# Moving the recurrent state update of the chunked attention stage from the Vector engine to PSUM accumulation on the tensor engine, with reordered engine steps and a trimmed last chunk

A Trainium2 kernel in raw Bass, reviewed for correctness before it was run.

## The reference

~~~python
import numpy as np
import jax
import jax.numpy as jnp
def _softmax(x, axis=-1):
    return jax.nn.softmax(x, axis=axis)
def _gelu(x):
    return jax.nn.gelu(x, approximate=True)
def _silu(x):
    return jax.nn.silu(x)
def _sigmoid(x):
    return jax.nn.sigmoid(x)
def _layernorm(x, axis=-1, eps=1e-05):
    m = jnp.mean(x, axis=axis, keepdims=True)
    v = jnp.var(x, axis=axis, keepdims=True)
    return (x - m) / jnp.sqrt(v + eps)
def _scatter_add(tgt, idx, src, axis=0):
    return tgt.at[idx].add(src)
def _segment_sum(src, seg, n):
    return jax.ops.segment_sum(src, seg, n)
kernel_name = 'mk_seq_preln_d1_jaxref_r4_c6da50'
def setup_inputs(seed: int=0):
    np.random.seed(seed)
    _w = jnp.asarray
    def _L0_attn_setup():
        import jax, jax.numpy as jnp
        import numpy as np
        B, T, D = (4, 1024, 256)
        HD = 64
        H = D // HD
        C = 64
        key = jax.random.key(seed)
        k1, k2, k3 = jax.random.split(key, 3)
        out = jax.random.normal(k1, (B, T, D), jnp.float32)
        W_write = jax.random.normal(k2, (D, D), jnp.float32) * 0.03
        W_read = jax.random.normal(k3, (D, D), jnp.float32) * 0.03
        decay = jnp.full((H,), 4.6, jnp.float32)
        log_alpha = jnp.log(jnp.full((H,), 0.03, jnp.float32))
        return {'out': out, 'W_write': W_write, 'W_read': W_read, 'decay': decay, 'log_alpha': log_alpha}
    _L0_attn_in = _L0_attn_setup()
    def _L0_ffn_setup():
        import jax, jax.numpy as jnp
        import numpy as np
        NUM_EXPERTS = 8
        TOP_K = 2
        key = jax.random.key(seed)
        ks = jax.random.split(key, 6)
        B, S, D, F = (2, 512, 256, 1024)
        E = NUM_EXPERTS
        sd = 1.0 / np.sqrt(D)
        sf = 1.0 / np.sqrt(F)
        return {'x': jax.random.normal(ks[0], (B, S, D), dtype=jnp.float32), 'gate_w': jax.random.normal(ks[1], (E, D), dtype=jnp.float32) * sd, 'w1': jax.random.uniform(ks[2], (F, E, D), dtype=jnp.float32, minval=-sd, maxval=sd), 'b1': jax.random.uniform(ks[3], (E, F), dtype=jnp.float32, minval=-sd, maxval=sd), 'w2': jax.random.uniform(ks[4], (D, E, F), dtype=jnp.float32, minval=-sf, maxval=sf), 'b2': jax.random.uniform(ks[5], (E, D), dtype=jnp.float32, minval=-sf, maxval=sf)}
    _L0_ffn_in = _L0_ffn_setup()
    _d = {'L0_attn_out': _L0_attn_in['out'], 'L0_attn_W_write': _L0_attn_in['W_write'], 'L0_attn_W_read': _L0_attn_in['W_read'], 'L0_attn_decay': _L0_attn_in['decay'], 'L0_attn_log_alpha': _L0_attn_in['log_alpha'], 'L0_ffn_gate_w': _L0_ffn_in['gate_w'], 'L0_ffn_w1': _L0_ffn_in['w1'], 'L0_ffn_b1': _L0_ffn_in['b1'], 'L0_ffn_w2': _L0_ffn_in['w2'], 'L0_ffn_b2': _L0_ffn_in['b2']}
    _x0 = _d['L0_attn_out']
    _d['L0_attn_out'] = jax.random.normal(jax.random.fold_in(jax.random.key(seed), 1), (2, 2048, 256), dtype=_x0.dtype)
    del _x0
    return _d
def reference(L0_attn_out, L0_attn_W_write, L0_attn_W_read, L0_attn_decay, L0_attn_log_alpha, L0_ffn_gate_w, L0_ffn_w1, L0_ffn_b1, L0_ffn_w2, L0_ffn_b2):
    def _L0_attn_ref(out, W_write, W_read, decay, log_alpha):
        import jax, jax.numpy as jnp
        import numpy as np
        B, T, D = (4, 1024, 256)
        HD = 64
        H = D // HD
        C = 64
        Bb, Tt, Dd = out.shape
        d, Hh, Cc = (HD, D // HD, C)
        out32 = out.astype(jnp.float32)
        gamma = jax.nn.sigmoid(decay)
        log_gamma = jnp.log(gamma)
        v = (out32 @ W_write.T).reshape(Bb, Tt, Hh, d).transpose(0, 2, 1, 3)
        rk = out32.reshape(Bb, Tt, Hh, d).transpose(0, 2, 1, 3)
        wk = jnp.pad(rk[:, :, :-1], ((0, 0), (0, 0), (1, 0), (0, 0)))
        BH = Bb * Hh
        gamma_bh = jnp.tile(gamma, Bb)
        log_gamma_bh = jnp.tile(log_gamma, Bb)
        nC = Tt // Cc
        v_ch = v.reshape(BH, nC, Cc, d).transpose(1, 0, 2, 3)
        rk_ch = rk.reshape(BH, nC, Cc, d).transpose(1, 0, 2, 3)
        wk_ch = wk.reshape(BH, nC, Cc, d).transpose(1, 0, 2, 3)
        p = jnp.arange(Cc)
        diffs = jnp.clip(p[:, None] - 1 - p[None, :], 0)
        causal = p[:, None] > p[None, :]
        M = jnp.exp(diffs[None].astype(jnp.float32) * log_gamma_bh[:, None, None]) * causal[None]
        g_p = gamma_bh[:, None] ** p[None, :].astype(jnp.float32)
        g_w = gamma_bh[:, None] ** (Cc - 1 - p)[None, :].astype(jnp.float32)
        g_C = gamma_bh ** Cc
        def scan_fn(W, chunk):
            rk_c, wk_c, v_c = chunk
            inter = jnp.einsum('bij,bcj->bci', W, rk_c) * g_p[:, :, None]
            S = jnp.einsum('bcd,bkd->bck', rk_c, wk_c)
            intra = jnp.einsum('bck,bkd->bcd', S * M, v_c)
            W_new = g_C[:, None, None] * W + jnp.einsum('bci,bcj->bij', v_c * g_w[:, :, None], wk_c)
            return (W_new, inter + intra)
        W0 = jnp.zeros((BH, d, d), jnp.float32)
        _, reads = jax.lax.scan(scan_fn, W0, (rk_ch, wk_ch, v_ch))
        reads = reads.transpose(1, 0, 2, 3).reshape(Bb, Hh, Tt, d)
        alpha = jnp.exp(log_alpha)[None, :, None, None]
        reads = (alpha * reads).transpose(0, 2, 1, 3).reshape(Bb, Tt, Dd)
        return out + (reads @ W_read.T).astype(out.dtype)
    def _L0_ffn_ref(x, gate_w, w1, b1, w2, b2):
        import jax, jax.numpy as jnp
        import numpy as np
        NUM_EXPERTS = 8
        TOP_K = 2
        logits = jnp.einsum('bsd,ed->bse', x, gate_w)
        probs = jax.nn.softmax(logits, axis=-1)
        topk_probs, topk_idx = jax.lax.top_k(probs, TOP_K)
        oh = jax.nn.one_hot(topk_idx, NUM_EXPERTS, dtype=x.dtype)
        h = jnp.einsum('bsd,fed,bske->bskf', x, w1, oh)
        h = h + jnp.take(b1, topk_idx, axis=0)
        h = jax.nn.gelu(h)
        y = jnp.einsum('bskf,def,bske->bskd', h, w2, oh)
        y = y + jnp.take(b2, topk_idx, axis=0)
        out = jnp.sum(y * topk_probs[..., None], axis=-2)
        return out
    x = L0_attn_out
    x = x + _L0_attn_ref(_layernorm(x, axis=-1), L0_attn_W_write, L0_attn_W_read, L0_attn_decay, L0_attn_log_alpha)
    x = x + _L0_ffn_ref(_layernorm(x, axis=-1), L0_ffn_gate_w, L0_ffn_w1, L0_ffn_b1, L0_ffn_w2, L0_ffn_b2)
    return x
_drawn_inputs = setup_inputs
def setup_inputs(seed=0):
    import zlib
    import numpy as np
    out = dict(_drawn_inputs(seed))
    spreads = {'L0_attn_decay': (4.599999904632568, 0.2), 'L0_attn_log_alpha': (-3.5065579414367676, 0.2)}
    factors = {'L0_ffn_b1': 8.0, 'L0_ffn_b2': 8.0}
    for name, (base, spread) in spreads.items():
        noise = np.random.default_rng([zlib.crc32(name.encode()), seed]).standard_normal(out[name].shape)
        drawn = base * np.exp(spread * noise) if base else spread * noise
        out[name] = jnp.asarray(drawn.astype(out[name].dtype))
    for name, factor in factors.items():
        out[name] = (out[name] * factor).astype(out[name].dtype)
    return out
~~~

## The kernel before

This version passed the check below.

Parts that the change does not touch are left out, as marked.

~~~python
from contextlib import ExitStack
import numpy as np
import concourse.bass as bass
from concourse import mybir
F32 = mybir.dt.float32
F16 = mybir.dt.float16
BF16 = mybir.dt.bfloat16
I32 = mybir.dt.int32
U32 = mybir.dt.uint32
ALU = mybir.AluOpType
ACT = mybir.ActivationFunctionType
AX = mybir.AxisListType
P = 128
B, T, D = 2, 2048, 256
H, HD = 4, 64
E, F = 8, 1024
KD = D // P
MF = F // P
NCH = T // P
TOK = B * T
EPS = 1e-5
TILE = 256
SQ = 32
NQ = P // SQ
CAP = TILE + TOK
HALF = TILE // 2
NW = -(-(2 * TOK - E * (TILE - 1)) // TILE)
NN = (2 * TOK - NW * TILE + E * (HALF - 1)) // HALF
NT = NW + NN
ROW = D + E + 1
WSCALE = 64.0
PIECE = 1024
NPIECE = E * 4
EW = 4 * 2 * PIECE
HIGH_LOW = ((0, 0), (0, 1), (1, 0))
LAG = 5
ROWS = 4
NE = 4
NF = NW - NE
WIDE = [i < NE or i % 2 == 0 for i in range(NT)]
assert NF == NN and sum(WIDE) == NW
GROUP = [sum(4 if w else 2 for w in WIDE[:i]) for i in range(NT + 1)]
UNIT = [sum(2 if w else 1 for w in WIDE[:i]) for i in range(NT + 1)]
NG = GROUP[NT]
GROUP_TILE = [i for i in range(NT) for _ in range(GROUP[i], GROUP[i + 1])]
STARTS = {GROUP[i]: i for i in range(2, NT)}
UNIT_TILE = [i for i in range(NT) for _ in range(UNIT[i], UNIT[i + 1])]
CONST = {}
# ... lines 49 to 54 left out
NCONST = _at
# ... lines 56 to 78 left out
def build(nc, x, w_write, w_read, decay, log_alpha, gate_w, experts, b1, b2, const, out):
    with ExitStack() as ctx:
        def sb(name, shape, dt=F32):
            return ctx.enter_context(nc.sbuf_tensor(name, shape, dt))
        def sem(name):
            return ctx.enter_context(nc.semaphore(name))
        sent = nc.dram_tensor("sent_rows", (E * CAP, ROW), F32, kind="Internal").ap()
# ... lines 86 to 89 left out
        def const_of(name, rows=P):
            a, w = CONST[name]
            return consts[0:rows, a:a + w]
        ident = const_of("ident")
        before = const_of("before")
        ident16 = sb("ident16", [P, P], F16)
        before16 = sb("before16", [P, P], BF16)
        ones16 = sb("ones16", [P, P], BF16)
        proj16 = sb("proj16", [P, 2, 2, KD * D], F16)
        wwT16 = proj16[:, :, 0].rearrange("p h (k d) -> p h k d", k=KD)
        wrT16 = proj16[:, :, 1].rearrange("p h (k d) -> p h k d", k=KD)
        gateT = sb("gateT", [P, KD, E])
        gam = sb("gam", [P, H])
        lng = sb("lng", [P, H + KD])
        alphas = sb("alphas", [P, H + KD])
        decayM = sb("decayM", [P, 2, KD, P])
        decayQ = sb("decayQ", [P, KD, P])
        decayK = sb("decayK", [P, H])
        decayC = sb("decayC", [P, KD])
        b1T = sb("b1T", [P, E, MF])
        minus_half = sb("minus_half", [P, 1])
        warm = sb("warm", [P, 1])
        zcol = sb("zcol", [P, B * KD, 1])
        base = sb("base", [P, E])
        token_i = sb("token_i", [P, 2 * NCH], I32)
        pad = sb("pad", [P, 2, ROW])
        tab = sb("tab", [P, 4 * E + 9 * NF])
        cmp, cmp2, cmp3 = (sb(n, [P, E * TOK // HALF]) for n in ("cmp", "cmp2", "cmp3"))
        tab_i = sb("tab_i", [P, 2 * NT], I32)
        tile_row_i = tab_i[:, 0:NT]
        tile_exp_i = tab_i[:, NT:2 * NT]
        tile_in = sb("tile_in", [P, 8, E + 1])
# ... lines 122 to 124 left out
        ARENA = 13144
# ... lines 126 to 138 left out
        scores = carve(2 * H * P).rearrange("p (b s k t) -> p b s k t", b=2, s=2, k=KD)
        state = carve(B * KD * HD).rearrange("p (b k i) -> p b k i", b=2, k=KD)
        end_early = at[0]
        res = carve(4 * 2 * D)
# ... lines 143 to 187 left out
        psum = ctx.enter_context(nc.psum_tensor("psum", [P, 8, 512], F32))
# ... lines 189 to 212 left out
        S = {n: sem(n) for n in (
# ... lines 214 to 253 left out
        def both(rows, n):
            return rows[0:B * T, :].rearrange("(b t) d -> t b d", b=B)[n * P:(n + 1) * P]
        def splits(n):
            return [2 * n, 2 * n + 1] if n < NCH else []
        def has(i):
# ... lines 259 to 274 left out
        def _(sp):
            def load_x(n, par):
                reached(sp, "res_done", n - 2)
                reached(sp, "xn_done", n - 2)
                sp.dma_start(xt[:, par], both(x_rows, n)).then_inc(x_in[par], 16)
            for src, dst in ((decay, gam), (log_alpha, alphas)):
# ... lines 281 to 288 left out
            def load_piece(j):
                reached(sp, "wlo_done", j - 4)
                o = (j + 1) * PIECE
                sp.dma_start(weights[:, o:o + PIECE], experts[j]).then_inc(w_in[j % 4], 16)
            for j in splits(0):
                load_piece(j)
            def step(n):
                par = n % 2
                if active(n + 1, 0) and n > 0:
                    load_x(n + 1, 1 - par)
                for j in splits(n + 1):
                    load_piece(j)
                if n in (4, 5):
                    sp.wait_ge(setup_dve, 18)
                    for e in range((n - 4) * E // 2, (n - 3) * E // 2):
                        sp.dma_start(sent[e * CAP:e * CAP + TILE, :].rearrange("(p c) w -> p (c w)", c=2),
                                     pad[:].rearrange("p c w -> p (c w)")).then_inc(pad_out, 16)
                    if n == 5:
                        sp.wait_ge(setup_pool, 3)
                        sp.dma_start(out[TOK:TOK + TILE, :].rearrange("(p c) d -> p (c d)", c=2),
                                     zrow).then_inc(zrow_out, 16)
                if n == NCH + 1:
                    sp.wait_ge(early_done, 1)
                    for m in range(NCH - LAG - ROWS, NCH - LAG):
                        scattered(sp, m)
                    for name in ("res_done", "xn_done", "keys_done", "xT_ps"):
                        reached(sp, name, NCH - 1)
                    load_rows(0)
                    load_rows(1)
                if active(n, 3):
                    m = n - 3
                    reached(sp, "x1_done", m)
                    if active(n, 1):
                        reached(sp, "res_done", m + 2)
                    sp.dma_start(both(out, m), res_of(m)).then_inc(x1_out[1 - par], 16)
            def load_rows(i):
                came(sp, "turned_done", i - 2)
                n = rows_of(i)
                r = sp.value_load(tile_row_i[0:1, i:i + 1], min_val=0, max_val=E * CAP - n)
                for q in range(NQ):
# ... lines 329 to 355 left out
        def _(pool):
# ... lines 357 to 365 left out
            def step(n):
                par = n % 2
                if active(n, 5):
                    m = n - 5
                    if m == 0:
                        pool.wait_ge(setup_dve, 18)
                    scattered(pool, m - ROWS)
                    pool.tensor_copy(row[:, m % ROWS, :, ROW - 1].bitcast(I32),
                                     token_i[:, 2 * m:2 * m + 2]).then_inc(S["token_done"], 1)
                for lag, moments, ve, rs, shift, got, mid, end, last, used, ago in (
# ... lines 376 to 379 left out
                    if active(n, lag):
# ... lines 381 to 383 left out
                        pool.tensor_scalar(ve, moments[:, :, 1], EPS, None, ALU.add)
                        pool.tensor_scalar(shift, moments[:, :, 0], -1.0, None, ALU.mult).then_inc(S[mid], 1)
                        reached(pool, mid, m)
                        pool.tensor_tensor(rs, ve, minus_half[:].to_broadcast([P, B]), ALU.pow).then_inc(S[end], 1)
                        reached(pool, end, m)
                        pool.tensor_tensor(shift, shift, rs, ALU.mult).then_inc(S[last], 1)
                if active(n, 0):
                    pool.tensor_scalar(gain1[par], rs1[par], 1.0, None, ALU.add).then_inc(S["gain1_done"], 1)
# ... lines 392 to 423 left out
        def _(a):
            a.wait_ge(decay_in, 32)
            a.activation(gam[:], gam[:], ACT.Exp, scale=-1.0).then_inc(setup_act, 1)
            a.wait_ge(setup_dve, 2)
            a.activation(lng[:, 0:H], gam[:], ACT.Ln).then_inc(setup_act, 1)
            a.wait_ge(setup_act, 2)
            a.wait_ge(const_in, 16)
            for h in range(H):
                a.activation(decayM[:, h % 2, h // 2, :], const_of("gap"), ACT.Exp, scale=lng[:, h:h + 1],
                             bias=alphas[:, h:h + 1])
            a.activation(decayK[:], lng[:, 0:H], ACT.Exp, scale=const_of("left")).then_inc(setup_act, 1)
            a.wait_ge(setup_dve, 6)
            for k in range(KD):
                a.activation(decayQ[:, k, :], const_of("index"), ACT.Exp, scale=lng[:, H + k:H + k + 1],
                             bias=alphas[:, H + k:H + k + 1]).then_inc(setup_act, 1)
            a.activation(decayC[:], lng[:, H:H + KD], ACT.Exp, scale=float(P)).then_inc(setup_act, 1)
            a.wait_ge(setup_act, 6)
            def split_high(j):
                a.wait_ge(w_in[j % 4], 16 * (j // 4 + 1))
                reached(a, "wlo_done", j - 1)
                a.activation(halves[:, j * 2 * PIECE:j * 2 * PIECE + PIECE], weights[:, (j + 1) * PIECE:(j + 2) * PIECE],
                             ACT.Copy, scale=WSCALE).then_inc(S["whi_done"], 1)
            def normed_transposed(m):
                reached(a, "mT_ps", m)
                reached(a, "logit_ps", m - 1)
                a.activation(xmT.rearrange("p b k t -> p (b k t)"), ps_mT.rearrange("p b k t -> p (b k t)"),
                             ACT.Copy).then_inc(S["mT_done"], 1)
            def high_tile(i):
                came(a, "turned_done", i)
                came(a, "h_ps", GROUP[max(i - 1, 0)] - 1)
                n = rows_of(i)
                a.activation(turned[:, i % 2, 0, :, 0:n].rearrange("p k (g t) -> p k g t", t=SQ),
                             tileT[:, 0:KD * n].rearrange("p (g k t) -> p k g t", k=KD, t=SQ),
                             ACT.Copy).then_inc(S2["thi_done"], 1)
            def exponential(m):
                reached(a, "shifted_done", m)
                a.activation(shifted, shifted, ACT.Exp).then_inc(S["exp_done"], 1)
            def normalise(m):
                reached(a, "shift2_done", m)
                if m < 2:
                    a.wait_ge(setup_dve, 14)
                scattered(a, m - ROWS)
                for b in range(B):
                    last = a.activation(row[:, m % ROWS, b, 0:D], res_of(m)[:, b], ACT.Identity, scale=rs2[:, b:b + 1],
                                        bias=shift2[:, b:b + 1])
                last.then_inc(S["xm_done"], 1)
            def chunk_keys(m):
                s = m % 2
                reached(a, "xn_done", m)
                reached(a, "state_ps", m - 2)
                for h in range(H):
                    d = slice(h * HD, (h + 1) * HD)
                    last = a.activation(keys[:, s, :, d], xn[:, s, :, d], ACT.Copy,
                                        scale=decayK[:, h:h + 1])
                last.then_inc(S["keys_done"], 1)
            def chunk_values(m):
                reached(a, "val_ps", m)
                reached(a, "state_ps", m - 1)
                reached(a, "read_ps", m - 1)
                a.activation(vals, ps_val, ACT.Copy, scale=1.0 / WSCALE).then_inc(S["val_done"], 1)
            def chunk_normalise(m):
                s = m % 2
                reached(a, "shift1_done", m)
                reached(a, "xT_ps", m - 2)
                for b in range(B):
                    last = a.activation(xn[:, s, b], xt[:, s, b], ACT.Identity, scale=rs1[s][:, b:b + 1],
                                        bias=shift1[s][:, b:b + 1])
                last.then_inc(S["xn_done"], 1)
            def reads_high(m):
                s = m % 2
                reached(a, "read_ps", m)
                reached(a, "proj_ps", m - 1)
                reached(a, "readlo_done", m - 1)
                a.activation(readsT[:, 0, s, :, :, 1:P + 1].rearrange("p b k t -> p (b k) t"),
                             ps_read.rearrange("p b k t -> p (b k) t"), ACT.Copy)
                a.activation(readsT[:, 0, 1 - s, :, :, 0:1].rearrange("p b k t -> p (b k) t"),
                             ps_read[:, :, :, P - 1:P].rearrange("p b k t -> p (b k) t"),
                             ACT.Copy).then_inc(S["read_done"], 1)
            def chunk_high(m):
                s = m % 2
                reached(a, "xT_ps", m)
                reached(a, "score_ps", m - 2)
                reached(a, "val_ps", m - 2)
                a.activation(xnT[:, 0, s, :, :, 0:P].rearrange("p b k t -> p (b k) t"),
                             ps_xT.rearrange("p b k t -> p (b k) t"), ACT.Copy).then_inc(S["xT_done"], 1)
            def last_column(m):
                if m < NCH:
                    reached(a, "xT_ps", m)
                reached(a, "read_ps", m - 3)
                s = (m - 1) % 2
                for k in range(KD):
                    src = zcol[:, 0:B] if m == NCH else ps_xT[:, :, k, 0:1]
                    a.activation(queries[:, s, :, k, P - 1:P], src, ACT.Copy, scale=decayQ[:, k, P - 1:P])
                src = zcol[:] if m == NCH else ps_xT[:, :, :, 0:1].rearrange("p b k t -> p (b k) t")
                a.activation(xnT[:, 0, s, :, :, P:P + 1].rearrange("p b k t -> p (b k) t"), src,
                             ACT.Copy).then_inc(S["xcol_done"], 1)
            def chunk_residual(m):
                s = m % 2
                reached(a, "gain1_done", m)
                loaded(a, x1_out[s], m - 4, s)
                for b in range(B):
                    last = a.activation(res_of(m)[:, b], xt[:, s, b], ACT.Identity, scale=gain1[s][:, b:b + 1],
                                        bias=shift1[s][:, b:b + 1])
                last.then_inc(S["res_done"], 1)
            def step(n):
                if n == 1:
                    a.wait_ge(proj_in, 32)
                    a.activation(proj16[:, 0].rearrange("p w c -> p (w c)"), proj_words.rearrange("p w c -> p (w c)"),
                                 ACT.Copy, scale=WSCALE).then_inc(setup_act, 1)
                if 1 < n <= NCH + 1:
                    last_column(n - 1)
                if active(n, 1):
                    chunk_high(n - 1)
                for j in splits(n)[0:1]:
                    split_high(j)
                if active(n, 1):
                    chunk_residual(n - 1)
                if active(n, 5):
                    exponential(n - 5)
                if active(n, 4):
                    normed_transposed(n - 4)
                if active(n, 2):
                    chunk_values(n - 2)
                for j in splits(n)[1:2]:
                    split_high(j)
                if active(n, 1):
                    chunk_keys(n - 1)
                if active(n, 0):
                    chunk_normalise(n)
                if n == NCH + 1:
                    high_tile(0)
                if active(n, 2):
                    reads_high(n - 2)
                if active(n, 3):
                    normalise(n - 3)
            stage_one(step)
            def gelu(g):
                i = GROUP_TILE[g]
                came(a, "h_ps", g)
                if g == GROUP[i]:
                    came(a, "prep_done", i)
                if g == 0:
                    for name in ("read_ps", "state_ps"):
                        reached(a, name, NCH - 1)
                came(a, "split_done", g - 2)
                n = rows_of(i)
                per = 2 * TILE // n
                for m in range(per):
                    mm = per * (g - GROUP[i]) + m
                    last = a.activation(act[:, g % 2, m * n:(m + 1) * n], ps_h[:, g % 2, m * n:(m + 1) * n],
                                        ACT.Gelu_apprx_tanh, scale=1.0 / WSCALE, bias=b1_cur[:, i % 2, mm:mm + 1])
                last.then_inc(S2["act_done"], 1)
            def scale(i):
                for u in units(i):
                    came(a, "ybias_done", u)
                    a.activation(yout[:, u % 4], yout[:, u % 4], ACT.Copy,
                                 scale=gate_cur[:, u % 8:u % 8 + 1]).then_inc(S2["yout_done"], 1)
            normed_transposed(NCH - 2)
            exponential(NCH - 3)
            exponential(NCH - 2)
# ... lines 584 to 586 left out
            high_tile(1)
            normed_transposed(NCH - 1)
            gelu(2)
            exponential(NCH - 1)
# ... lines 591 to 599 left out
        def _(v):
            v.wait_ge(setup_act, 1)
            v.tensor_scalar(gam[:], gam[:], 1.0, None, ALU.add).then_inc(setup_dve, 1)
            v.wait_ge(setup_dve, 1)
            v.reciprocal(gam[:], gam[:]).then_inc(setup_dve, 1)
            for got, table in ((1, alphas), (2, lng)):
                v.wait_ge(setup_act, got)
                for side in range(2):
                    rows = slice(side * HD, (side + 1) * HD)
                    v.tensor_copy(table[rows, H:H + KD],
                                  table[rows, 0:H].rearrange("p (k s) -> p k s", s=2)[:, :, side]).then_inc(setup_dve, 1)
            v.memset(ones16[:], 1.0).then_inc(setup_dve, 1)
            v.wait_ge(const_in, 16)
            v.tensor_copy(base[:], const_of("region")).then_inc(setup_dve, 1)
            v.tensor_copy(token_i[:], const_of("token")).then_inc(setup_dve, 1)
            v.tensor_copy(ident16[:], ident).then_inc(setup_dve, 1)
            v.tensor_copy(before16[:], before).then_inc(setup_dve, 1)
            v.wait_ge(setup_pool, 4)
            for c in range(2):
                a0 = CONST["padtoken"][0] + c
                v.tensor_copy(pad[:, c, ROW - 1:ROW].bitcast(I32), consts[:, a0:a0 + 1]).then_inc(setup_dve, 1)
            v.wait_ge(setup_dve, 13)
            def split_low(j):
                reached(v, "whi_done", j)
                v.scalar_tensor_tensor(out=halves[:, j * 2 * PIECE + PIECE:(j + 1) * 2 * PIECE],
# ... lines 625 to 633 left out
            def largest(m):
# ... lines 635 to 643 left out
                last.then_inc(S["top_at_done"], 1)
            def choose(m):
                reached(v, "top_at_done", m)
                v.tensor_tensor(pick[:], const_of("experts").unsqueeze(1).unsqueeze(1).to_broadcast([P, B, 2, E]),
# ... lines 648 to 652 left out
            def weigh_gates(m):
                reached(v, "exp_done", m)
                v.tensor_reduce(esum, shifted, AX.X, ALU.add).then_inc(S["esum_done"], 1)
                reached(v, "mask_done", m)
                v.tensor_tensor(masked, shifted, mask[:], ALU.mult).then_inc(S["masked_done"], 1)
            def place(m):
                reached(v, "rank_ps", m)
# ... lines 660 to 666 left out
                v.tensor_tensor(picked[:], pick[:], slots.unsqueeze(2).to_broadcast([P, B, 2, E]),
                                ALU.mult).then_inc(S["picked_done"], 1)
                reached(v, "rsum_done", m)
                reached(v, "masked_done", m)
                scattered(v, m - ROWS)
                v.tensor_tensor(row[:, m % ROWS, :, D:D + E], masked, rsum.unsqueeze(2).to_broadcast([P, B, E]),
                                ALU.mult).then_inc(S["gates_done"], 1)
                reached(v, "picked_done", m)
                with nc.allow_low_precision(reason="whole numbers below 2**24"):
                    v.tensor_reduce(slot_i[:, m % ROWS], picked[:].rearrange("p b k e -> p (b k) e"), AX.X,
                                    ALU.add).then_inc(S["slot_i_done"], 1)
            def residual(m):
                reached(v, "proj_ps", m)
                reached(v, "res_done", m)
                v.scalar_tensor_tensor(out=res_of(m), in0=ps_proj, scalar=1.0 / WSCALE, in1=res_of(m),
                                       op0=ALU.mult, op1=ALU.add).then_inc(S["x1_done"], 1)
            def residual_stats(m):
                reached(v, "moments2_done", m - 1)
                reached(v, "x1_done", m)
# ... lines 686 to 688 left out
            def residual_moments(m):
# ... lines 690 to 693 left out
                last.then_inc(S["moments2_done"], 1)
            def logits(m):
                reached(v, "logit_ps", m)
                reached(v, "top_at_done", m - 1)
                v.tensor_copy(logit, ps_logit).then_inc(S["logit_done"], 1)
            def chunk_stats(m):
                s = m % 2
                reached(v, "moments1_done", m - 1)
                loaded(v, x_in[s], m, s)
                for b in range(B):
                    last = v.bn_stats(stats1[:, b], xt[:, s, b])
                last.then_inc(S["stats1_done"], 1)
            def carry(m):
                if m == 0:
                    v.wait_ge(setup_act, 6)
                reached(v, "state_ps", m)
                reached(v, "read_ps", m)
                reached(v, "state_done", m - 1)
                for k in range(KD):
                    last = v.scalar_tensor_tensor(out=state[:, :, k], in0=state[:, :, k], scalar=decayC[:, k:k + 1],
                                                  in1=ps_state[:, :, k], op0=ALU.mult, op1=ALU.add)
                last.then_inc(S["state_done"], 1)
            def chunk_low(m):
                s = m % 2
                reached(v, "xT_done", m)
                reached(v, "xcol_done", m - 1)
                last = v.tensor_tensor(xnT[:, 1, s, :, :, 0:P].rearrange("p b k t -> p (b k) t"),
                                       ps_xT.rearrange("p b k t -> p (b k) t"),
                                       xnT[:, 0, s, :, :, 0:P].rearrange("p b k t -> p (b k) t"),
                                       ALU.subtract)
                if m > 0:
                    last = v.tensor_tensor(xnT[:, 1, 1 - s, :, :, P:P + 1].rearrange("p b k t -> p (b k) t"),
                                           ps_xT[:, :, :, 0:1].rearrange("p b k t -> p (b k) t"),
                                           xnT[:, 0, 1 - s, :, :, P:P + 1].rearrange("p b k t -> p (b k) t"),
                                           ALU.subtract)
                last.then_inc(S["xlo_done"], 1)
            def weigh_scores(m):
                if m == 0:
                    v.wait_ge(setup_act, 7)
                    v.scalar_tensor_tensor(out=proj16[:, 1].rearrange("p w c -> p (w c)"),
                                           in0=proj_words.rearrange("p w c -> p (w c)"), scalar=WSCALE,
                                           in1=proj16[:, 0].rearrange("p w c -> p (w c)"), op0=ALU.mult,
                                           op1=ALU.subtract).then_inc(setup_dve, 1)
                    for side in range(2):
                        for k in range(KD):
                            v.tensor_tensor(decayM[:, side, k, :], decayM[:, side, k, :], before,
                                            ALU.mult).then_inc(setup_dve, 1)
                    v.wait_ge(setup_dve, 18)
                reached(v, "score_ps", m)
                reached(v, "read_ps", m - 1)
                for b in range(B):
                    last = v.tensor_tensor(scores[:, b].rearrange("p s k t -> p s (k t)"), ps_score[:, :, b],
                                           decayM[:].rearrange("p s k t -> p s (k t)"), ALU.mult)
                last.then_inc(S["score_done"], 1)
            def chunk_queries(m):
                s = m % 2
                if m == 0:
                    v.wait_ge(setup_act, 6)
                reached(v, "read_ps", m - 2)
                for b in range(B):
                    last = v.tensor_tensor(queries[:, s, b, :, 0:P - 1], ps_xT[:, b, :, 1:P],
                                           decayQ[:, :, 0:P - 1], ALU.mult)
                last.then_inc(S["queries_done"], 1)
            def reads_low(m):
# ... lines 758 to 765 left out
            def step(n):
                if n == NCH:
                    early()
                if active(n, 0):
                    chunk_stats(n)
                if active(n, 5):
                    largest(n - 5)
                if active(n, 1):
                    chunk_low(n - 1)
                if n == NCH + 1:
                    reached(v, "xcol_done", NCH - 1)
                    v.tensor_copy(xnT[:, 1, (NCH - 1) % 2, :, :, P:P + 1].rearrange("p b k t -> p (b k) t"),
                                  zcol[:]).then_inc(S["xlo_done"], 1)
                if active(n, 3):
                    carry(n - 3)
                if active(n, 0):
                    moments(n)
                for j in splits(n)[0:1]:
                    split_low(j)
                if active(n, 3):
                    residual(n - 3)
                if active(n, 2):
                    weigh_scores(n - 2)
                if active(n, 3):
                    residual_stats(n - 3)
                if active(n, 5):
                    choose(n - 5)
                if active(n, 3):
                    residual_moments(n - 3)
                if n == NCH + 1:
                    turn(0)
                for j in splits(n)[1:2]:
                    split_low(j)
                if active(n, 5):
                    weigh_gates(n - 5)
                if active(n, 1):
                    chunk_queries(n - 1)
                if active(n, 5):
                    place(n - 5)
                if n == NCH + 1:
                    low_tile(0)
                if active(n, 2):
                    reads_low(n - 2)
                if active(n, 4):
                    logits(n - 4)
            count = [0]
            def link(ins):
                count[0] += 1
                ins.then_inc(table_step, 1)
                v.wait_ge(table_step, count[0])
            tiles, ends, firsts, spare = (tab[:, i * E:(i + 1) * E] for i in range(4))
            t_shift, t_exp, t_begin, t_off, t_end, t_first, t_own, t_base, t_start = (
                tab[:, 4 * E + i * NF:4 * E + (i + 1) * NF] for i in range(9))
            def count_tiles(rows, steps, n):
                c3 = cmp[:, 0:E * n].rearrange("p (e j) -> p e j", e=E)
                link(v.tensor_tensor(c3, rows.unsqueeze(2).to_broadcast([P, E, n]),
                                     const_of(steps).unsqueeze(1).to_broadcast([P, E, n]), ALU.is_gt))
                link(v.tensor_reduce(tiles, c3, AX.X, ALU.add))
                c4 = cmp[:, 0:E * E].rearrange("p (e j) -> p e j", e=E)
                link(v.tensor_tensor(c4, tiles.unsqueeze(1).to_broadcast([P, E, E]),
                                     const_of("upto").rearrange("p (e j) -> p e j", e=E), ALU.mult))
                link(v.tensor_reduce(ends, c4, AX.X, ALU.add))
            def early():
# ... lines 829 to 839 left out
                c6 = cmp2[:, 0:NE * E].rearrange("p (t e) -> p t e", t=NE)
                link(v.tensor_tensor(c6, c5, spread, ALU.mult))
                v.tensor_scalar(t_base[:, t], t_exp[:, t], float(CAP), float(TILE), ALU.mult, ALU.add)
                v.tensor_scalar(spare, spare, float(NE), None, ALU.min)
                link(v.tensor_reduce(t_begin[:, t], c6, AX.X, ALU.max))
# ... lines 845 to 847 left out
                link(v.scalar_tensor_tensor(out=t_start[:, t], in0=t_off[:, t], scalar=float(TILE), in1=t_base[:, t],
                                            op0=ALU.mult, op1=ALU.add))
                v.scalar_tensor_tensor(out=firsts, in0=firsts, scalar=float(TILE), in1=const_of("region"),
                                       op0=ALU.mult, op1=ALU.add)
# ... lines 852 to 1007 left out
        def _(pe):
# ... lines 1009 to 1029 left out
            def score_experts(m):
# ... lines 1031 to 1037 left out
                last.then_inc(S["logit_ps"], 1)
            def rank(m):
                reached(pe, "mask_done", m)
                if m == 0:
                    pe.wait_ge(setup_dve, 18)
                reached(pe, "x1_done", min(m + 2, NCH - 1))
                if m > NCH - LAG:
# ... lines 1045 to 1047 left out
                pe.matmul(ps_total, ones16[:], mask[:, 0], start=True, stop=False)
                pe.matmul(ps_total, ones16[:], mask[:, 1], start=False, stop=True).then_inc(S["rank_ps"], 1)
            def turn_chunk(m):
                s = m % 2
                reached(pe, "xn_done", m)
                reached(pe, "queries_done", m - 1)
                for b in range(B):
                    for k in range(KD):
                        last = pe.transpose(ps_xT[:, b, k], xn[:, s, b, k * P:(k + 1) * P], ident)
                last.then_inc(S["xT_ps"], 1)
            def weigh(m):
                s = m % 2
# ... lines 1060 to 1070 left out
            def values(m):
# ... lines 1072 to 1074 left out
                if m == 0:
                    pe.wait_ge(setup_dve, 14)
                for b in range(B):
                    for at, (k, x, w) in enumerate(three):
# ... lines 1079 to 1081 left out
            def reads(m):
                s = m % 2
                reached(pe, "val_done", m)
                reached(pe, "state_done", m - 1)
                reached(pe, "queries_done", m)
                if m == 0:
# ... lines 1088 to 1090 left out
                for b in range(B):
                    for k in range(KD):
                        for side in range(2):
                            h = 2 * k + side
                            pe.matmul(ps_read[side * HD:(side + 1) * HD, b, k], vals[:, b, h * HD:(h + 1) * HD],
                                      scores[:, b, side, k], start=(b == 0 and k == 0), stop=True,
                                      skip_group_check=True)
                for b in range(B):
                    for k in range(KD):
                        for side in range(2):
                            d = slice(side * HD, (side + 1) * HD)
                            last = pe.matmul(ps_read[d, b, k], state[d, b, k], queries[d, s, b, k],
                                             start=False, stop=True, skip_group_check=True)
                last.then_inc(S["read_ps"], 1)
            def states(m):
                s = m % 2
                reached(pe, "keys_done", m)
                for b in range(B):
                    for h in range(H):
                        d, cols = slice(h % 2 * HD, (h % 2 + 1) * HD), slice(h * HD, (h + 1) * HD)
                        last = pe.matmul(ps_state[d, b, h // 2], keys[:, s, b, cols], vals[:, b, cols],
                                         start=True, stop=True)
                last.then_inc(S["state_ps"], 1)
            def step(n):
                if active(n, 1):
                    turn_chunk(n - 1)
                if active(n, 3):
                    project(n - 3)
                if active(n, 4):
                    turn_normed(n - 4)
                if active(n, 2):
                    weigh(n - 2)
                if active(n, 2):
                    values(n - 2)
                if active(n, 4):
                    score_experts(n - 4)
                if active(n, 2):
                    reads(n - 2)
                if active(n, 5):
                    rank(n - 5)
                if active(n, 2):
                    states(n - 2)
            stage_one(step)
            def w1_of(e, k, lo, m):
                return halves[:, bass.ds(e * EW + ((2 * k + lo) * PIECE + m * P), P)]
            def w2_of(e, m):
                both_halves = halves[:, bass.ds(e * EW + (2 * (2 + m // 4) * PIECE + m % 4 * D), 2 * PIECE)]
                return both_halves.rearrange("p (l c) -> p l c", l=2)[:, :, 0:D]
            e_of = {}
            def load_experts(i):
                k = min(NE, NT - i)
                _, got = nc.values_load_multi_w_load_instructions(
                    tile_exp_i[0:1, i:i + k], engines=(mybir.EngineType.PE,), min_val=0, max_val=E - 1,
# ... lines 1144 to 1207 left out
def kernel(L0_attn_out, L0_attn_W_write, L0_attn_W_read, L0_attn_decay, L0_attn_log_alpha,
# ... lines 1209 to 1229 left out
    args = [nc.dram_tensor(f"in_{n}", v.shape, mybir.dt.from_np(v.dtype), kind="ExternalInput").ap()
            for n, v in arrays.items()]
    out = nc.dram_tensor("out", (TOK + TILE, D), F32, kind="ExternalOutput").ap()
# ... lines 1233 to 1236 left out
~~~

## The change

The change takes the decay-and-add of the running state off the busy Vector engine. The tensor engine multiplies the old state by a diagonal matrix `fade` holding `decayC` and accumulates it onto the keys-by-values product in `ps_state`, and the Scalar engine then copies the result into `state`. The per-chunk work on the Scalar, Vector and tensor engines is reordered so that critical results come earlier in each step. The keys and state update of the last chunk, which nothing reads, are dropped, and the waits that named them are lowered by one.

~~~diff
--- before.py
+++ after.py
@@ -105,8 +105,9 @@
         decayM = sb("decayM", [P, 2, KD, P])
         decayQ = sb("decayQ", [P, KD, P])
         decayK = sb("decayK", [P, H])
         decayC = sb("decayC", [P, KD])
+        fade = sb("fade", [P, KD, P])
         b1T = sb("b1T", [P, E, MF])
         minus_half = sb("minus_half", [P, 1])
         warm = sb("warm", [P, 1])
         zcol = sb("zcol", [P, B * KD, 1])
@@ -310,10 +311,11 @@
                 if n == NCH + 1:
                     sp.wait_ge(early_done, 1)
                     for m in range(NCH - LAG - ROWS, NCH - LAG):
                         scattered(sp, m)
-                    for name in ("res_done", "xn_done", "keys_done", "xT_ps"):
+                    for name in ("res_done", "xT_ps"):
                         reached(sp, name, NCH - 1)
+                    reached(sp, "keys_done", NCH - 2)
                     load_rows(0)
                     load_rows(1)
                 if active(n, 3):
                     m = n - 3
@@ -466,8 +468,11 @@
                 for b in range(B):
                     last = a.activation(row[:, m % ROWS, b, 0:D], res_of(m)[:, b], ACT.Identity, scale=rs2[:, b:b + 1],
                                         bias=shift2[:, b:b + 1])
                 last.then_inc(S["xm_done"], 1)
+            def carry(m):
+                reached(a, "state_ps", m)
+                a.activation(state, ps_state, ACT.Copy).then_inc(S["state_done"], 1)
             def chunk_keys(m):
                 s = m % 2
                 reached(a, "xn_done", m)
                 reached(a, "state_ps", m - 2)
@@ -529,28 +534,30 @@
                 if n == 1:
                     a.wait_ge(proj_in, 32)
                     a.activation(proj16[:, 0].rearrange("p w c -> p (w c)"), proj_words.rearrange("p w c -> p (w c)"),
                                  ACT.Copy, scale=WSCALE).then_inc(setup_act, 1)
+                if active(n, 3):
+                    carry(n - 3)
                 if 1 < n <= NCH + 1:
                     last_column(n - 1)
                 if active(n, 1):
                     chunk_high(n - 1)
+                if active(n, 1):
+                    chunk_residual(n - 1)
                 for j in splits(n)[0:1]:
                     split_high(j)
-                if active(n, 1):
-                    chunk_residual(n - 1)
+                if active(n, 4):
+                    normed_transposed(n - 4)
+                if 1 <= n < NCH:
+                    chunk_keys(n - 1)
+                if active(n, 2):
+                    chunk_values(n - 2)
                 if active(n, 5):
                     exponential(n - 5)
-                if active(n, 4):
-                    normed_transposed(n - 4)
-                if active(n, 2):
-                    chunk_values(n - 2)
+                if active(n, 0):
+                    chunk_normalise(n)
                 for j in splits(n)[1:2]:
                     split_high(j)
-                if active(n, 1):
-                    chunk_keys(n - 1)
-                if active(n, 0):
-                    chunk_normalise(n)
                 if n == NCH + 1:
                     high_tile(0)
                 if active(n, 2):
                     reads_high(n - 2)
@@ -562,10 +569,10 @@
                 came(a, "h_ps", g)
                 if g == GROUP[i]:
                     came(a, "prep_done", i)
                 if g == 0:
-                    for name in ("read_ps", "state_ps"):
-                        reached(a, name, NCH - 1)
+                    reached(a, "read_ps", NCH - 1)
+                    reached(a, "state_ps", NCH - 2)
                 came(a, "split_done", g - 2)
                 n = rows_of(i)
                 per = 2 * TILE // n
                 for m in range(per):
@@ -702,18 +709,8 @@
                 loaded(v, x_in[s], m, s)
                 for b in range(B):
                     last = v.bn_stats(stats1[:, b], xt[:, s, b])
                 last.then_inc(S["stats1_done"], 1)
-            def carry(m):
-                if m == 0:
-                    v.wait_ge(setup_act, 6)
-                reached(v, "state_ps", m)
-                reached(v, "read_ps", m)
-                reached(v, "state_done", m - 1)
-                for k in range(KD):
-                    last = v.scalar_tensor_tensor(out=state[:, :, k], in0=state[:, :, k], scalar=decayC[:, k:k + 1],
-                                                  in1=ps_state[:, :, k], op0=ALU.mult, op1=ALU.add)
-                last.then_inc(S["state_done"], 1)
             def chunk_low(m):
                 s = m % 2
                 reached(v, "xT_done", m)
                 reached(v, "xcol_done", m - 1)
@@ -737,9 +734,11 @@
                     for side in range(2):
                         for k in range(KD):
                             v.tensor_tensor(decayM[:, side, k, :], decayM[:, side, k, :], before,
                                             ALU.mult).then_inc(setup_dve, 1)
-                    v.wait_ge(setup_dve, 18)
+                    for k in range(KD):
+                        v.tensor_scalar(fade[:, k], ident, decayC[:, k:k + 1], None, ALU.mult).then_inc(setup_dve, 1)
+                    v.wait_ge(setup_dve, 20)
                 reached(v, "score_ps", m)
                 reached(v, "read_ps", m - 1)
                 for b in range(B):
                     last = v.tensor_tensor(scores[:, b].rearrange("p s k t -> p s (k t)"), ps_score[:, :, b],
@@ -776,39 +775,37 @@
                     reached(v, "xcol_done", NCH - 1)
                     v.tensor_copy(xnT[:, 1, (NCH - 1) % 2, :, :, P:P + 1].rearrange("p b k t -> p (b k) t"),
                                   zcol[:]).then_inc(S["xlo_done"], 1)
                 if active(n, 3):
-                    carry(n - 3)
+                    residual(n - 3)
                 if active(n, 0):
                     moments(n)
+                if active(n, 5):
+                    choose(n - 5)
+                if active(n, 3):
+                    residual_stats(n - 3)
+                if active(n, 2):
+                    weigh_scores(n - 2)
                 for j in splits(n)[0:1]:
                     split_low(j)
-                if active(n, 3):
-                    residual(n - 3)
-                if active(n, 2):
-                    weigh_scores(n - 2)
-                if active(n, 3):
-                    residual_stats(n - 3)
-                if active(n, 5):
-                    choose(n - 5)
                 if active(n, 3):
                     residual_moments(n - 3)
                 if n == NCH + 1:
                     turn(0)
-                for j in splits(n)[1:2]:
-                    split_low(j)
                 if active(n, 5):
                     weigh_gates(n - 5)
                 if active(n, 1):
                     chunk_queries(n - 1)
+                if active(n, 4):
+                    logits(n - 4)
                 if active(n, 5):
                     place(n - 5)
+                for j in splits(n)[1:2]:
+                    split_low(j)
                 if n == NCH + 1:
                     low_tile(0)
                 if active(n, 2):
                     reads_low(n - 2)
-                if active(n, 4):
-                    logits(n - 4)
             count = [0]
             def link(ins):
                 count[0] += 1
                 ins.then_inc(table_step, 1)
@@ -1104,13 +1101,20 @@
                 last.then_inc(S["read_ps"], 1)
             def states(m):
                 s = m % 2
                 reached(pe, "keys_done", m)
+                if m == 1:
+                    pe.wait_ge(setup_dve, 20)
                 for b in range(B):
                     for h in range(H):
                         d, cols = slice(h % 2 * HD, (h % 2 + 1) * HD), slice(h * HD, (h + 1) * HD)
                         last = pe.matmul(ps_state[d, b, h // 2], keys[:, s, b, cols], vals[:, b, cols],
-                                         start=True, stop=True)
+                                         start=True, stop=(m == 0), skip_group_check=True)
+                if m > 0:
+                    for b in range(B):
+                        for k in range(KD):
+                            last = pe.matmul(ps_state[:, b, k], fade[:, k], state[:, b, k], start=False, stop=True,
+                                             skip_group_check=True)
                 last.then_inc(S["state_ps"], 1)
             def step(n):
                 if active(n, 1):
                     turn_chunk(n - 1)
@@ -1121,15 +1125,15 @@
                 if active(n, 2):
                     weigh(n - 2)
                 if active(n, 2):
                     values(n - 2)
+                if active(n, 5):
+                    rank(n - 5)
                 if active(n, 4):
                     score_experts(n - 4)
                 if active(n, 2):
                     reads(n - 2)
-                if active(n, 5):
-                    rank(n - 5)
-                if active(n, 2):
+                if 2 <= n <= NCH:
                     states(n - 2)
             stage_one(step)
             def w1_of(e, k, lo, m):
                 return halves[:, bass.ds(e * EW + ((2 * k + lo) * PIECE + m * P), P)]
~~~

## The check

The check is the build for the chip, then a run in the instruction-level simulator with its race detector on. The run must end, and the outputs must be finite and agree with the reference within bounds. The ways it can end:

A. it passes
B. a data race: two accesses to the same memory (SBUF, PSUM or DRAM) that nothing orders, a PSUM bank conflict among them
C. a semaphore race: a wait that different increments can meet, or an increment or clear that is not ordered with a wait and can change what the wait sees
D. deadlock or hang: instructions wait on each other for ever, whether the build finds the cycle, the simulator stops, or the run times out
E. NaN or inf turns up in an output or on the way
F. wrong values: finite, but they differ from the reference by more than the check allows
G. a read of memory that was never written or still holds another tile's data, or an access out of bounds
H. the build refuses the kernel: no space, an operand or instruction that the hardware rules do not allow, or a check of the builder such as low-precision accumulation
I. the chip stops the program with an error

## The review, before the run

**PSUM accumulation in `states`: least trust.** Each of the eight products (b, h) is still issued with `start=True, stop=(m == 0), skip_group_check=True`. Only after all eight do the four `fade` matmuls run with `start=False`.

The Trainium skill (PSUM page) says that a starting matmul clears the written-bits of the whole 2 KiB bank over the quadrants it writes. A later non-starting matmul overwrites wherever the bit is clear. `ps_state` holds B·KD·HD = 256 fp32 columns, half a bank. Its layout line is not shown, but score (2), xT, val, read, proj and mT already fill seven banks, so one bank for the state is the natural reading.

Trace partitions 0–63:
- (b0,h0) sets the bits of block (0,0).
- (b0,h2) starts, clears them, and sets (0,1).
- (b1,h0) clears again and sets (1,0).
- (b1,h2) clears again and sets (1,1).

Partitions 64–127 go the same way with h1 and h3. When the `fade` matmuls arrive, only block (1,1) has its bits set and accumulates. Blocks (0,0), (0,1) and (1,0) are overwritten with `decayC * state`, and the new keys-by-values product is lost.

The kernel itself shows that the simulator clears bank-wide. `reads` uses `start=(b == 0 and k == 0)`, and its other blocks rely on that one start to overwrite the previous chunk. That version passed. `states` did not adopt the pattern.

Effect: chunk 0 is right, because no fade runs. From m = 1 on, three of the four blocks hold only chunk 0's state, decayed. `reads(2)` is the first reader, so 14 of 16 chunks are affected. With gamma near 0.99, a 128-token decay is about 0.28, so the lost history is a large part of the inter-chunk read. The attention term is roughly 0.3–0.4 in size, so errors are on the order of 0.1–0.3 in the residual, and some top-2 choices will flip. All values stay finite.

**Deadlock and counts.**
- The tail calls `exponential(NCH - 3)` and `normed_transposed(NCH - 2)`, so `stage_one` ends at n = NCH+1.
- `carry(n-3)` therefore reaches m = NCH-2, which matches `if 2 <= n <= NCH` for `states` and `1 <= n < NCH` for `chunk_keys`.
- `chunk_values(NCH-1)` needs only `state_ps` NCH-2. The waits in `gelu` and SP are lowered to match.
- `rank(n-5)` now precedes `reads`. Of its visible waits, `mask_done` and `x1_done` come from DVE work placed before `weigh_scores`, and chunk 0's wait for 18 on `setup_dve` is met by DVE work three steps earlier, so no cycle appears.
- `logits(n-4)` now precedes `place(n-5)`.

**`state` ordering.** `carry(m)` waits on `state_ps` m, and PE issues that after `reads(m)` and the fade reads. `reads(m+1)` waits on `state_done` m before the next use. The dropped `read_ps` wait is implied.

**PSUM reads by ACT.** `states(n-2)` comes after `reads(n-2)`, which waits for `carry(n-3)`. `weigh(n-2)` needs the low part of column P, which depends on ACT work issued after that carry. The moved `rank` and `score_experts` are therefore also ordered after it.

**Setup.** `setup_dve` counts 13, then 14 for `proj16`, 18 for `decayM`, 20 for `fade`. DVE and `states(1)` wait for 20. `decayC` is covered by `setup_act` 7.

**Row loads.** `xT_ps` NCH-1 implies `xn_done` NCH-1. `keys_done` NCH-2 covers the last reader of `xn` on ACT.

**Layout.** `fade[:, k]` is diagonal, so its transpose is harmless. `decayC[:, k]` already carries the head for each partition half.

**`logit` reuse.** `logits(n-4)` still waits on `top_at_done` n-5, which the last reader of `logit` raises.

**Space.** `fade` adds 1 KiB per partition, which probably fits.

A 2%, B 5%, C 1%, D 4%, E 1%, F 84%, G 1%, H 2%, I 0%.

Forecast: F.

## The result

The version gave wrong values.

~~~text
output 0 (2, 2048, 256): relative error 1.414e-01 (under 2e-2 is asked for); farthest at (0, 264, 154): -4.406595230102539 for -1.5915457010269165
~~~

## The repair

A later version passed the same check. Against the failing version:

~~~diff
--- before.py
+++ after.py
@@ -1102,19 +1102,19 @@
             def states(m):
                 s = m % 2
                 reached(pe, "keys_done", m)
                 if m == 1:
                     pe.wait_ge(setup_dve, 20)
                 for b in range(B):
                     for h in range(H):
                         d, cols = slice(h % 2 * HD, (h % 2 + 1) * HD), slice(h * HD, (h + 1) * HD)
                         last = pe.matmul(ps_state[d, b, h // 2], keys[:, s, b, cols], vals[:, b, cols],
-                                         start=True, stop=(m == 0), skip_group_check=True)
+                                         start=(b == 0 and h < 2), stop=True, skip_group_check=True)
                 if m > 0:
                     for b in range(B):
                         for k in range(KD):
                             last = pe.matmul(ps_state[:, b, k], fade[:, k], state[:, b, k], start=False, stop=True,
                                              skip_group_check=True)
                 last.then_inc(S["state_ps"], 1)
             def step(n):
                 if active(n, 1):
                     turn_chunk(n - 1)
~~~

## Why

**The fault.** In `states` all eight keys-by-values products are issued with `start=True`. The four `fade` products, issued afterwards with `start=False`, are meant to add to them:

`last = pe.matmul(ps_state[d, b, h // 2], keys[:, s, b, cols], vals[:, b, cols], start=True, stop=(m == 0), skip_group_check=True)`

A starting matmul clears the written-bits of its whole bank over the quadrants it writes, but leaves the data outside its own output there. A non-starting matmul overwrites where the bit is clear. The blocks of `ps_state` share one bank. The layout line is left out, but the repair's pass fits this: with blocks in several banks, its single start per partition half could not reset the others.

**Order of events, partitions 0–63.** The writes come as (b0,h0), (b0,h2), (b1,h0), (b1,h2), and each start clears the bits the one before had set. Partitions 64–127 do the same with h1 and h3. When the `fade` matmuls run, only block (b1, k1) still has its bits. Blocks (b0,k0), (b0,k1) and (b1,k0) are overwritten by `decayC * state`, and the new product is lost.

**How the message follows.**
- At m = 0 no `fade` matmul runs, so the state copied by `carry` is right.
- From m = 1 on, the three blocks hold only chunk 0's state decayed m times.
- `reads(m)` waits on `reached(pe, "state_done", m - 1)`, so `reads(1)` is right and `reads(2)` is the first wrong one.
- The reported farthest element is at token 264 = 2·128 + 8, in chunk 2, the first one affected.
- Everything stays finite, nothing waits for ever, and the relative error is 0.141 against a bound of 0.02.

Before the change every product could start on its own. Nothing accumulated into `ps_state` later, because the Vector engine did the decay and the add.

**The repair.** `start=(b == 0 and h < 2)` leaves one start per partition half: h = 0 clears quadrants 0–1 and h = 1 clears quadrants 2–3. The other six products find clear bits, overwrite the previous chunk's data and set their bits. When the `fade` matmuls arrive, all four blocks have their bits set, so they add. This cures the fault. `reads` already used the same pattern in `start=(b == 0 and k == 0)`.

The same line also changes `stop=(m == 0)` to `stop=True`. Hardware gives `last_mm` no effect, so on that ground this part should be neutral, but no run tries the two halves of the line apart. `skip_group_check=True`, the waits for 20 on `setup_dve`, the reordered steps and the dropped last chunk are the same in the failing and passing versions, so they did not cause the failure.

**Not settled.** The element is off by about 2.8. Whether that comes from changed expert choices for the token or from the attention term alone is not shown. No run dumps `ps_state` or `state`.

## On a chip

It would do harm on the chip too. The Trainium skill's PSUM page states, as measured on trn2, that a starting matmul clears the bits of the whole bank in the quadrants it writes, and that a group whose bits are cleared this way gets wrong numbers and no error. The run of the failing version shown here is in the simulator; none on a chip is shown.

## The review in hindsight

The review named the fault and its letter. The deciding step was following the bits one partition half at a time through the eight starts and asking which blocks could still accumulate when the `fade` matmuls arrived. It backed the bank-wide clear with code that had already passed, the single start in `reads`, instead of resting on the rule alone.

The one loose link was that `ps_state` fits in a single bank. That was inferred by counting the other buffers, since the layout line is left out, and the repair bears it out. The prediction that `reads(2)` is the first wrong reader agrees with the farthest element at token 264. Its estimate of the error's size and of flipped expert choices was rough: the run shows the bound exceeded and one output element off by about 2.8, and does not show whether an expert choice flipped.

## What to carry to other kernels

When a PSUM result that used to be final becomes the base of a later accumulation, go over every `start` in that bank again. Starts that were harmless when each block stood alone clear the neighbours' bits, and that now matters.
List the matmuls in issue order per bank and quadrant, and check that each `start=False` matmul finds its block's bits set where it is meant to add and clear where it is meant to overwrite. With the blocks in disjoint columns, one start per chunk in each quadrant, on the first product issued there, is the pattern that passed here.
`skip_group_check=True` does not make such a group correct: the failing version carried it and gave wrong values.
